# A change to a kernel

A Trainium2 kernel in raw Bass. Each change is traced through the code before it is run; then its result is given, and at the end why.

## The inputs

From the reference program:

~~~python
kernel_name = 'mk_hybrid_d1_jaxref_r8_1fccc2'
~~~

The reference program's inputs, by name, type and shape:

~~~text
L0_attn_a_x: float32 [8, 512, 128]
L0_attn_a_W_qkv: float32 [128, 3072]
L0_attn_a_RF: float32 [16, 64, 64]
L0_attn_a_W_out: float32 [1024, 128]
L0_attn_a_b_out: float32 [128]
L0_attn_b_w_qkvb: float32 [3088, 128]
L0_attn_b_w_o: float32 [128, 1024]
L0_attn_b_ln_g: float32 [128]
L0_attn_b_ln_b: float32 [128]
L0_ffn_Wr: float32 [128, 8]
L0_ffn_W1: float32 [8, 128, 512]
L0_ffn_W2: float32 [8, 512, 128]
~~~

## The kernel

This version passes the check below. Parts that the changes do not touch are left out, as marked.

~~~python
from contextlib import ExitStack
import concourse.bass as bass
from concourse import mybir
F32 = mybir.dt.float32
U32 = mybir.dt.uint32
ALU = mybir.AluOpType
ACT = mybir.ActivationFunctionType
AX_X = mybir.AxisListType.X
P = 128
BATCH, SEQ, DIM = 8, 512, 128
NT = SEQ // P
HEADS, DH = 16, 64
PAIRS = HEADS // 2
# ... lines 14 to 17 left out
EXPERTS, FF = 8, 512
FC = FF // P
TOKENS = BATCH * SEQ
SLOTS, HID_SLOTS, W1_SLOTS, W1_AHEAD = 20, 4, 6, 4
BLOCKS = 2 * TOKENS // P + EXPERTS - 1
REGION = TOKENS + P
UNUSED = EXPERTS * REGION
ROW = DIM + 2
# ... lines 26 to 37 left out
FOUR = 4
FOURS = P // FOUR
KEYS, SECOND_ONES, QUERIES, PITCH = FOUR, (T + 1) * FOUR, (T + 2) * FOUR, (2 * T + 2) * FOUR
class Kernel:
    def __init__(self, nc, ctx):
        self.nc, self.ctx = nc, ctx
        self.passed = self.sem("passed")
    def sem(self, name):
        return self.ctx.enter_context(self.nc.semaphore(name))
    def sb(self, ctx, name, shape, dt=F32):
        return ctx.enter_context(self.nc.sbuf_tensor(name, shape, dt))
    def pb(self, ctx, name, shape=(P, 512), dt=F32):
        return ctx.enter_context(self.nc.psum_tensor(name, list(shape), dt))
def wait_apart(eng, sem, value, passed):
    eng.wait_ge(sem, value)
    eng.sem_inc(passed, 1)
class LayerNorm:
    def __init__(self, K, ctx, tag, n):
# ... lines 56 to 61 left out
        self.passed = K.passed
        self.var_ready = K.sem(f"{tag}_var_ready")
        self.rstd_ready = K.sem(f"{tag}_rstd_ready")
    def statistics(self, dve, tiles, k, eps=LN_EPS, first=0):
        for n, x in enumerate(tiles):
            ins = dve.bn_stats(self.stats[:, first + n, :], x)
        ins.then_inc(self.stats_step, 1)
        wait_apart(dve, self.stats_step, 2 * k + 1, self.passed)
        for n in range(first, first + len(tiles)):
# ... lines 71 to 73 left out
        dve.tensor_scalar(self.var_eps[:, first:first + len(tiles)], self.meanvar[:, first:first + len(tiles), 1], eps, None,
                          ALU.add).then_inc(self.var_ready, 1)
    def root(self, pool, minus_half, k, first=0, last=None):
        last = self.n if last is None else last
        pool.wait_ge(self.var_ready, k + 1)
        pool.tensor_tensor(self.rstd[:, first:last], self.var_eps[:, first:last], minus_half[:, first:last], ALU.pow)\
            .then_inc(self.rstd_ready, 1)
    def apply(self, dve, tiles, outs, k, first=0):
        dve.wait_ge(self.rstd_ready, k + 1)
        for n, (x, o) in enumerate(zip(tiles, outs), first):
            ins = dve.tensor_scalar(o, x, self.meanvar[:, n, 0:1], self.rstd[:, n:n + 1], ALU.subtract, ALU.mult)
        return ins
class Router:
    STEPS = 16
    def __init__(self, K, C, ctx, tag, bank, tiles, ids, rows, more_slots=()):
        self.C, self.bank, self.tiles, self.ids, self.rows = C, bank, tiles, ids, rows
# ... lines 90 to 101 left out
        self.before = K.sb(ctx, f"{tag}_before", [P, NT, EXPERTS])
# ... lines 103 to 120 left out
        self.slot, self.earlier = slot, earlier
# ... lines 122 to 138 left out
    def choose(self, dve, r):
# ... lines 140 to 142 left out
        wait_apart(dve, self.route_step, r * self.STEPS + 1, self.ln.passed)
# ... lines 144 to 146 left out
        wait_apart(dve, self.route_step, r * self.STEPS + 2, self.ln.passed)
# ... lines 148 to 206 left out
    def root(self, pool, r):
        self.ln.root(pool, self.C["minus_half"], r)
    def send_one(self, pool, r, i):
        if i == 0:
            wait_apart(pool, self.place_ready, r + 2, self.ln.passed)
        n, k = i // 2, i % 2
        pool.indirect_dma_start(self.rows, bass.IndirectOffsetOnAxis(self.place_id[:, k, n:n + 1], 0),
                                self.sent[:, n, k, :], None).then_inc(self.sent_done[self.slot], 16)
    def send(self, pool, r):
        for i in range(2 * NT):
            self.send_one(pool, r, i)
    def sent_all(self, sp, uses):
        for sem, n in zip(self.sent_done, uses):
            wait_apart(sp, sem, n * 2 * NT * 16, self.ln.passed)
class BlockTable:
    PARTS = 4
    def __init__(self, K, C, tag, rows, scratch, bounds):
        self.C, self.rows, self.scratch, self.bounds = C, rows, scratch, bounds
# ... lines 225 to 240 left out
    def store_unused(self, sp):
        sp.dma_start(self.rows[UNUSED:UNUSED + P, :], self.C["filler"][:, :]).then_inc(self.filler_stored, 16)
    def store_tail(self, sp, e):
# ... lines 244 to 246 left out
        sp.dma_start(self.rows[bass.ds(end, P), :], self.C["filler"][:, :]).then_inc(self.filler_stored, 16)
# ... lines 248 to 256 left out
    def part(self, dve, phase, i):
# ... lines 258 to 260 left out
        if i == 0:
            self.count(dve, phase, last, filled, regions)
# ... lines 263 to 268 left out
    def count(self, dve, phase, last, filled, regions):
# ... lines 270 to 280 left out
    def limits(self, dve, phase, lo):
        rows, ends = self.n_blocks.unsqueeze(1).to_broadcast([P, EXPERTS + 1, EXPERTS]), self.ends
        self.then(dve, dve.tensor_tensor(self.upto_all, rows, self.C["below"][:, :, :], ALU.mult))
# ... lines 284 to 318 left out
def load_experts(eng, C, inp, w_in):
    for e in range(EXPERTS):
        eng.dma_start(C["w1"][:, e, :], inp["W1"][e]).then_inc(w_in, 16)
        eng.dma_start(C["w2"][:, e, :, :], inp["W2"][e].rearrange("(a p) c -> p a c", p=P)).then_inc(w_in, 16)
def store_less_last(dve, rows, done, last):
    n = rows.shape[1]
    dve.tensor_tensor(rows[:, :, 0:DIM - 1], rows[:, :, 0:DIM - 1],
                      rows[:, :, DIM - 1:DIM].to_broadcast([rows.shape[0], n, DIM - 1]), ALU.subtract).then_inc(done[0], 1)
    dve.wait_ge(done[0], done[1] + 1)
    dve.memset(rows[:, :, DIM - 1:DIM], last).then_inc(done[0], 1)
class AttentionWeights:
    FILLS = 14
    def __init__(self, K, C, A, early, later, widest, banks):
        self.C, self.A, self.banks = C, A, banks
# ... lines 333 to 351 left out
    def load_qkv(self, sp, inp):
        for sem, lo, hi in ((0, HD, 2 * HD), (1, 0, HD), (1, 2 * HD, 3 * HD)):
            sp.dma_start(self.w_qkv[:, lo:hi], inp["W_qkv"][:, lo:hi]).then_inc(self.w_in[sem], 16)
    def load_blocks(self, act, inp):
        act.wait_ge(self.ident_step, 2)
        for hh in range(2):
            rows = slice(hh * DH, (hh + 1) * DH)
            act.dma_start(self.rf_blk[rows, :, hh, :], inp["RF"].rearrange("(p e) d r -> e d p r", e=2)[hh]).then_inc(self.blk_in, 16)
            act.dma_start(self.wout_blk[rows, :, hh, :],
                          inp["W_out"].rearrange("(p e d) c -> e d p c", e=2, d=DH)[hh]).then_inc(self.blk_in, 16)
    def constants(self, pool):
        C, step = self.C, self.ident_step
# ... lines 364 to 375 left out
    def later_constants(self, pool):
        C, A, step = self.C, self.A, self.ident_step
# ... lines 378 to 382 left out
        pool.memset(A["of_head"][:, :, :], 0.0).then_inc(step, 1)
        for j in range(4):
            pool.wait_ge(step, 9 + j)
            by_head = A["of_head"][:, :, :].rearrange("p a (e r) -> p a e r", e=2)
# ... lines 387 to 390 left out
        C = self.C
# ... lines 392 to 405 left out
    def tables(self, dve):
        C = self.C
        for j in range(BLOCKS):
# ... lines 409 to 418 left out
        dve.tensor_copy(self.A["vo"][:, :, DIM], C["ident"][:, P - 1:P].to_broadcast([P, HEADS]))\
            .then_inc(self.masks_ready, 1)
    def read(self, eng, copy, n):
# ... lines 422 to 424 left out
        if kind in ("qT", "kT", "vT"):
            first = ("qT", "kT", "vT").index(kind) * PAIRS + 4 * i
            ins = copy(self.w_qkvT[:, first:first + 4, :], b[:, :].rearrange("p (a c) -> p a c", a=4))
        elif kind == "vo":
            ins = copy(self.A["vo"][:, 4 * i:4 * i + 4, 0:DIM], b[:, :].rearrange("p (a c) -> p a c", a=4))
        else:
            ins = copy(self.A[kind][:, i * 512:i * 512 + 512], b[:, :])
        ins.then_inc(self.bank_read[n % 2], 1)
    def fold(self, pe):
        pe.wait_ge(self.ident_step, 6)
        for n, (kind, i) in enumerate(self.fills):
# ... lines 436 to 438 left out
            if kind in ("qT", "kT", "vT"):
                if i == 0 and kind in ("kT", "qT"):
                    pe.wait_ge(self.w_in[0 if kind == "kT" else 1], 16 if kind == "kT" else 32)
                first = ("qT", "kT", "vT").index(kind) * PAIRS + 4 * i
                for j in range(4):
                    q = first + j
# ... lines 445 to 454 left out
            else:
                if n == 6:
                    pe.wait_ge(self.blk_in, 64)
                first = 4 * i
                self.wait_read(pe, (0 if kind == "feat_k" else 2) + i)
                for j in range(4):
                    q = first + j
# ... lines 462 to 464 left out
class MemoryWeights:
    FILLS = 9
    def __init__(self, K, C):
        self.C = C
# ... lines 469 to 472 left out
    def load(sp, C, inp):
        qkvb = inp["w_qkvb"].rearrange("(p e r) c -> e r p c", e=2, r=3 * DH + 1)
# ... lines 475 to 478 left out
        sp.dma_start(C["beta_rows"][:, 0, :], inp["w_qkvb"].rearrange("(h r) c -> h r c", h=HEADS)[:, 3 * DH, :])\
            .then_inc(C["brows_in"], 16)
        sp.dma_start(C["wo_rows"][:, :], inp["w_o"]).then_inc(C["brows_in"], 16)
# ... lines 482 to 488 left out
        C, ident = self.C, self.C["ident"]
# ... lines 490 to 502 left out
            ins.then_inc(self.bank_full, 1)
    def read(self, act, banks):
        C = self.C
        for n in range(self.FILLS):
            b = banks[n % len(banks)]
            act.wait_ge(self.bank_full, self.full0 + n + 1)
            if n < 6:
                dst, o = (C["b_qkT"], n) if n < 4 else (C["b_vT"], n - 4)
                ins = act.copy(dst[:, o * 512:o * 512 + 512], b[:, :])
            elif n == 6:
                ins = act.copy(C["b_betaT"][:, 0:HEADS], b[:, 0:HEADS])
            else:
                ins = act.copy(C["b_oT"][:, 4 * (n - 7):4 * (n - 7) + 4, :], b[:, :].rearrange("p (a c) -> p a c", a=4))
            ins.then_inc(self.bank_read, 1)
def linear_attention(K, C, A, inp, normd, rows, parts):
    nc = K.nc
    x = C["x"]
    with ExitStack() as ctx:
        xn = [K.sb(ctx, f"a_xn{i}", [P, NT, DIM]) for i in range(2)]
        xnT = [K.sb(ctx, f"a_xnT{i}", [P, SEQ]) for i in range(2)]
        phik = K.sb(ctx, "phik", [P, NT, HD])
        phiqT = [K.sb(ctx, f"phiqT{i}", [P, PAIRS, SEQ]) for i in range(2)]
        rn_wide = K.sb(ctx, "a_rn_wide", [P, PAIRS, SEQ])
        kxT = K.sb(ctx, "kxT", [P, HD])
        kv = [K.sb(ctx, f"kv{i}", [P, PAIRS, DIM + 1]) for i in range(2)]
        ksum_blk = K.sb(ctx, "ksum_blk", [P, PAIRS, 32])
        norm = K.sb(ctx, "a_norm", [P, P])
        rnorm = K.sb(ctx, "a_rnorm", [P, P])
        ln = LayerNorm(K, ctx, "a_ln", NT)
# ... lines 532 to 543 left out
        kv_done = K.sem("a_kv_done")
        kv_ready = K.sem("a_kv_ready")
        ksum_ready = K.sem("a_ksum_ready")
        norm_done = K.sem("a_norm_done")
        norm_step = K.sem("a_norm_step")
        rnorm_ready = K.sem("a_rnorm_ready")
        spread_done = K.sem("a_spread_done")
        phiq_scaled = K.sem("a_phiq_scaled")
        bias_added = K.sem("a_bias_added")
        y_done = K.sem("a_y_done")
# ... lines 554 to 572 left out
        router = Router(K, C, ctx, "f_route", t_bank, tiles, lambda t: C["part_ids"][:, t * NT:(t + 1) * NT, :],
                        rows)
        LAST = BATCH - 1
        F = ExpertLayer.FLOATS
        phik_flat = phik[:, :, :].rearrange("p n c -> p (n c)")
        phiq_flat = phiqT[LAST % 2 - 1][:, :, :].rearrange("p a n -> p (a n)")
        rn_flat = rn_wide[:, :, :].rearrange("p a n -> p (a n)")
        o, W = F["w1_now"] + F["blkT"], F["hidT"]
        wide_y = (phiq_flat.shape[1] - W) // DIM
        homes = {"w1_now": phik_flat[:, 0:F["w1_now"]], "blkT": phik_flat[:, F["w1_now"]:o], "hidT": phiq_flat[:, 0:W],
                 "blk": [rn_flat[:, u * ROW:(u + 1) * ROW] for u in range(ExpertLayer.BLOCK_SLOTS)],
                 "y": [phiq_flat[:, W + u * DIM:W + (u + 1) * DIM] for u in range(wide_y)]
                 + [phik_flat[:, o + u * DIM:o + (u + 1) * DIM] for u in range(ExpertLayer.BLOCK_SLOTS - wide_y)]}
        block_table = BlockTable(K, C, "f", rows, rn_flat[:, ExpertLayer.BLOCK_SLOTS * ROW:][:, 0:1280], ((0, A_FULL), (A_FULL, BLOCKS)))
        ffn = ExpertLayer(K, C, ctx, "f", 0, rows, parts, homes, wide_bank[0:2], ring, wide_bank[2:4])
        later = phiqT[1][:, :, :].rearrange("p a n -> p (a n)")
        weights = AttentionWeights(K, C, A, phik_flat, later, rn_flat, wide_bank + [y_bank, t_bank])
        block = ctx.enter_context(nc.Block())
        def route_slot(r):
            router.use(r % 2, r // 2)
        @block.sync
        def _(sp):
            def spread_norm(t):
                wait_apart(sp, rnorm_ready, t + 1, K.passed)
                for half in range(2 if t > 0 else 0):
                    wait_apart(sp, rn_loaded[half], 32 * t, K.passed)
                for j in range(4):
                    sp.dma_start(normd[:, j * P:(j + 1) * P], rnorm[32 * j:32 * j + HEADS, :]).then_inc(rn_stored, 16)
                wait_apart(sp, rn_stored, 64 * (t + 1), K.passed)
                if t > 0:
                    sp.wait_ge(phiq_scaled, 8 * t)
                for half in range(2):
                    for hh in range(2):
                        sp.dma_start(rn_wide[hh * DH:(hh + 1) * DH, 4 * half:4 * half + 4, :],
                                     normd.rearrange("(p e) s -> e p s", e=2)[hh, 4 * half:4 * half + 4].partition_broadcast(DH))\
                            .then_inc(rn_loaded[half], 16)
            weights.load_qkv(sp, inp)
            for t in range(BATCH):
                sp.dma_start(x_of(t), inp["x"][t].rearrange("(p g) c -> p g c", p=P)).then_inc(x_in[min(t, 2)], 16)
                if t == 1:
                    sp.dma_start(C["b_out"][:, :], inp["b_out"].partition_broadcast(P)).then_inc(x_in[2], 16)
                    sp.dma_start(C["w_r"][:, :], inp["Wr"]).then_inc(x_in[2], 16)
                    wait_apart(sp, weights.blk_in, 64, K.passed)
            sp.dma_start(C["ln_g"][:, :], inp["ln_g"].partition_broadcast(P)).then_inc(x_in[2], 16)
            sp.dma_start(C["ln_b"][:, :], inp["ln_b"].partition_broadcast(P)).then_inc(x_in[2], 16)
            MemoryWeights.load(sp, C, inp)
            sp.wait_ge(weights.masks_ready, 5)
            block_table.store_unused(sp)
            load_experts(sp, C, inp, C["w_in"][0])
            for t in range(LAST):
                spread_norm(t)
            wait_apart(sp, block_table.table_ready, 1, K.passed)
            wait_apart(sp, phiq_scaled, 8 * LAST, K.passed)
            router.sent_all(sp, (BATCH // 2 - 1, BATCH // 2 - 1))
            for j in range(BLOCKS):
                if 0 <= j - A_TAILS < EXPERTS:
                    block_table.store_tail(sp, j - A_TAILS)
                if j == A_FULL:
                    block_table.tails_stored(sp)
                    wait_apart(sp, block_table.table_ready, 2, K.passed)
                    router.sent_all(sp, (BATCH // 2, BATCH // 2))
                ffn.fetch(sp, j)
            load_first_part(sp, K, C, ffn, parts, 0)
        @block.tensor
        def _(pe):
# ... lines 638 to 645 left out
            def features(t, par, ks):
                for k in ks:
# ... lines 648 to 653 left out
                    if k < 8:
                        n, half = k // 2, k % 2
                        ins = pe.matmul(bank[:, :], xnT[par][:, n * P:(n + 1) * P],
                                        A["feat_k"][:, half * 512:half * 512 + 512], start=True, stop=True)
                    else:
                        p = k - 8
                        ins = pe.matmul(bank[:, :], A["feat_q"][:, p * P:(p + 1) * P], xnT[par][:, :], start=True, stop=True)
# ... lines 661 to 675 left out
            def keys_times_values(t, par):
                for i, (a, b, bank) in enumerate(KV_PARTS):
                    pe.wait_ge(kxT_ready, 2 * t + (1 if b <= 4 else 2))
                    for p in range(a, b):
                        for hh in range(2):
                            h = 2 * p + hh
                            o = (p - a) * (DIM + 1)
                            ins = pe.matmul(wide_bank[bank][hh * DH:(hh + 1) * DH, o:o + DIM + 1],
                                            kxT[:, h * DH:(h + 1) * DH], A["vo"][:, h, :], start=True, stop=True)
                    ins.then_inc(kv_done, 1)
            def normalizers(t, par):
# ... lines 687 to 692 left out
                ins.then_inc(norm_done, 1)
            def spread_norm(t, half):
# ... lines 695 to 699 left out
                for q in range(4):
                    for j in range(4):
                        r = slice(32 * j, 32 * j + 32)
                        ins = pe.matmul(wide_bank[j][:, q * P:(q + 1) * P], A["of_head"][r, 4 * half + q, :], rnorm[r, :],
                                        start=True, stop=True)
                ins.then_inc(spread_done, 1)
            def output(t, par, tiles_of):
                for n in tiles_of:
# ... lines 708 to 710 left out
                    ins.then_inc(y_done, 1)
            def output_by_pairs(t, par):
# ... lines 713 to 715 left out
                for p in range(PAIRS):
                    if p == PAIRS // 2:
                        pe.wait_ge(phiq_scaled, 8 * t + 8)
                    for n in range(NT):
                        ins = pe.matmul(y_of(t)[:, n * P:(n + 1) * P], phiqT[par][:, p, n * P:(n + 1) * P], kv[par][:, p, 0:DIM],
                                        start=(p == 0 and n == 0), stop=(p == PAIRS - 1 and n == NT - 1), skip_group_check=True)
                        if p == PAIRS - 1:
                            ins.then_inc(y_done, 1)
            def last_body(t, par):
                keys_times_x(t, par)
                route_slot(t - 2)
# ... lines 727 to 738 left out
            def body(t, par):
# ... lines 740 to 743 left out
                if t > 1:
                    route_slot(t - 2)
# ... lines 746 to 756 left out
                if t > 0:
                    route_slot(t - 1)
# ... lines 759 to 775 left out
            for j in range(BLOCKS):
                if j + 2 < BLOCKS:
                    ffn.turn(pe, j + 2)
                if j + 1 < BLOCKS:
                    ffn.hidden(pe, j + 1)
                ffn.output(pe, j)
                if j in (3, 5, 8):
                    route_slot(LAST - 1)
                    (router.turn, router.score, router.rank)[(3, 5, 8).index(j)](pe, LAST - 1)
                elif j in (11, 13, 16):
                    route_slot(LAST)
                    (router.turn, router.score, router.rank)[(11, 13, 16).index(j)](pe, LAST)
        @block.scalar
        def _(act):
# ... lines 790 to 797 left out
            def body(t, par):
                more = has_next(t, 1)
                if t > 1:
                    route_slot(t - 2)
# ... lines 802 to 807 left out
                for i, (a, b, bank) in enumerate(KV_PARTS):
                    act.wait_ge(kv_done, 3 * t + i + 1)
                    act.copy(kv[par][:, a:b, :], wide_bank[bank][:, 0:(b - a) * (DIM + 1)].rearrange("p (a c) -> p a c", a=b - a))\
                        .then_inc(kv_ready, 1)
                if more:
                    features(t + 1, 1 - par, range(2, 11))
                    if t > 0:
                        route_slot(t - 1)
# ... lines 816 to 819 left out
            weights.load_blocks(act, inp)
# ... lines 821 to 829 left out
            for j in range(BLOCKS):
                if j + 2 < BLOCKS:
                    ffn.turned(act, j + 2)
                if j + 1 < BLOCKS:
# ... lines 834 to 836 left out
                    router.turned(act, LAST - 1)
                elif j == 7:
                    router.exponent(act, LAST - 1)
                elif j == 11:
                    router.turned(act, LAST)
                elif j == 15:
                    router.exponent(act, LAST)
            load_first_part(act, K, C, ffn, parts, 1)
        def pace(t, i):
            if i == 1:
                return kv_done, 3 * t + 3
            if i == 2:
                return norm_done, t + 1
            return y_done, NT * (t - 1) + min(i - 2, NT)
        @block.gpsimd
        def _(pool):
            def body(t, par):
                if has_next(t, 2):
                    ln.root(pool, C["minus_half"], t + 2)
                if t > 1:
                    route_slot(t - 2)
                for i in range(2 * NT if t > 1 else 0):
                    if i and t < LAST:
                        sem, count = pace(t, i)
                        wait_apart(pool, sem, count, K.passed)
                    router.send_one(pool, t - 2, i)
                if 0 < t < LAST:
                    route_slot(t - 1)
                    router.root(pool, t - 1)
            weights.constants(pool)
            pool.wait_ge(weights.masks_ready, 4)
            ln.root(pool, C["minus_half"], 0)
            ln.root(pool, C["minus_half"], 1)
            weights.later_constants(pool)
            over_batches(body)
            router.root(pool, LAST - 1)
            for j in range(BLOCKS):
                ffn.scatter(pool, j)
                if j == 1:
                    router.root(pool, LAST)
                elif j == 10:
                    route_slot(LAST - 1)
                    router.send(pool, LAST - 1)
                elif j == 16:
                    route_slot(LAST)
                    router.send(pool, LAST)
        @block.vector
        def _(dve):
            def normalize(t, par):
                if t >= 2:
                    dve.wait_ge(kx_done, 2 * (t - 2) + 2)
                ln.apply(dve, data_tiles(t), [xn[par][:, n, 0:DATA] for n in range(NT)], t).then_inc(xn_ready, 1)
            def add_output(t):
                dve.wait_ge(y_done, NT * (t + 1))
                dve.wait_ge(bias_added, t + 1)
                dve.tensor_tensor(x_of(t), x_of(t), y_of(t)[:, :].rearrange("p (a c) -> p a c", a=NT), ALU.add)\
                    .then_inc(y_added, 1)
                dve.wait_ge(y_added, t + 1)
            def scale(t, par, half):
# ... lines 896 to 899 left out
            def scale_last(t, par, half):
                dve.wait_ge(spread_done, half + 1)
# ... lines 902 to 905 left out
            def body(t, par):
# ... lines 907 to 915 left out
                if t > 1:
                    route_slot(t - 2)
# ... lines 918 to 931 left out
                dve.wait_ge(norm_done, t + 1)
# ... lines 933 to 945 left out
                if 0 < t < LAST:
                    route_slot(t - 1)
# ... lines 948 to 974 left out
            route_slot(LAST - 1)
            router.statistics(dve, LAST - 1)
            for j in range(BLOCKS):
                if j + W1_AHEAD < BLOCKS:
                    ffn.take(dve.tensor_copy, dve, j + W1_AHEAD)
                if j == 0:
                    add_output(LAST)
                    route_slot(LAST - 1)
# ... lines 983 to 985 left out
                elif j == 4:
                    route_slot(LAST)
                    router.normalize(dve, LAST)
                elif j == 7:
                    route_slot(LAST - 1)
# ... lines 991 to 994 left out
                elif j == 15:
                    route_slot(LAST)
# ... lines 997 to 1002 left out
class ExpertLayer:
    BLOCK_SLOTS = SLOTS
    FLOATS = {"blkT": HID_SLOTS * P, "hidT": HID_SLOTS * FC * P, "w1_now": W1_SLOTS * FF}
    def __init__(self, K, C, ctx, tag, n_use, rows, parts, homes, t_bank, hid_bank, y_bank):
        self.K, self.C, self.rows, self.parts = K, C, rows, parts
        self.first, self.n_use = n_use * BLOCKS, n_use
# ... lines 1009 to 1014 left out
        self.F = C["ffn_sems"]
# ... lines 1016 to 1018 left out
    def takes(self, j):
        return (0 if self.taker(j) == "w1_copied" else self.first) + sum(self.taker(i) == self.taker(j) for i in range(j + 1))
    def slot(self, j):
        return self.first + j, j % SLOTS
    def of_pair(self, q, rounds):
        whole = sum(j % SLOTS // 2 == q for j in range(BLOCKS))
        return 16 * (self.n_use * whole + min(2 * rounds, whole))
    def fetch(self, sp, j):
        b, u = self.slot(j)
        row = sp.value_load(self.C["table"][0:1, 0, j:j + 1], min_val=0, max_val=UNUSED)
        if j >= SLOTS:
            sp.wait_ge(self.F["y_stored"][u // 2], self.of_pair(u // 2, j // SLOTS))
        sp.dma_start(self.blk[u], self.rows[bass.ds(row, P), :]).then_inc(self.F["blk_in"][u // 2], 16)
    def stored(self, sp):
        for q in range(SLOTS // 2):
            sp.wait_ge(self.F["y_stored"][q], self.of_pair(q, BLOCKS))
    def scatter(self, pool, j):
        b, u = self.slot(j)
        wait_apart(pool, self.F["y_ready"], b + 1, self.K.passed)
        pool.indirect_dma_start(self.parts, bass.IndirectOffsetOnAxis(self.blk[u][:, DIM + 1:ROW].bitcast(U32), 0),
                                self.y[u], None, bounds_check=2 * TOKENS - 1, oob_is_err=False)\
            .then_inc(self.F["y_stored"][u // 2], 16)
    def weights_loaded(self, pe):
        pe.wait_ge(self.w_in, 32 * EXPERTS)
    def turn(self, pe, j):
        b, u = self.slot(j)
        pe.wait_ge(self.F["blk_in"][u // 2], self.of_pair(u // 2, j // SLOTS + 1))
        if b >= 2:
            pe.wait_ge(self.F["blkT_ready"], b - 1)
        pe.transpose(self.t_bank[j % 2][:, 0:P], self.blk[u][:, 0:DIM], self.C["ident"][:, :]).then_inc(self.F["blkT_done"], 1)
    def hidden(self, pe, j):
        b = self.first + j
        pe.wait_ge(self.F["blkT_ready"], b + 1)
        pe.wait_ge(self.F[self.taker(j)], self.takes(j))
        if b >= 2:
            pe.wait_ge(self.F["hid_ready"], b - 1)
# ... lines 1055 to 1057 left out
        ins.then_inc(self.F["hid_done"], 1)
    def output(self, pe, j):
        b = self.first + j
        e = pe.value_load(self.C["table"][0:1, 1, j:j + 1], min_val=0, max_val=EXPERTS - 1)
        pe.wait_ge(self.F["hid_ready"], b + 1)
        if b >= 2:
            pe.wait_ge(self.F["y_ready"], b - 1)
# ... lines 1065 to 1068 left out
        ins.then_inc(self.F["y_done"], 1)
    def turned(self, act, j):
        b = self.first + j
        act.wait_ge(self.F["blkT_done"], b + 1)
        act.copy(self.blkT[:, b % HID_SLOTS, :], self.t_bank[j % 2][:, 0:P]).then_inc(self.F["blkT_ready"], 1)
    def relu(self, act, j):
        b = self.first + j
        act.wait_ge(self.F["hid_done"], b + 1)
        act.activation(self.hidT[:, b % HID_SLOTS, :, :], self.hid_bank[j % 2][:, :].rearrange("p (f n) -> p f n", f=FC),
                       ACT.Relu).then_inc(self.F["hid_ready"], 1)
    def take(self, copy, eng, j):
        b = self.first + j
        e = eng.value_load(self.C["table"][0:1, 1, j:j + 1], min_val=0, max_val=EXPERTS - 1)
        if b >= W1_SLOTS:
            eng.wait_ge(self.F["hid_done"], b - W1_SLOTS + 1)
        copy(self.w1_now[:, b % W1_SLOTS, :], self.C["w1"][:, bass.ds(e, 1), :].rearrange("p a f -> p (a f)"))\
            .then_inc(self.F[self.taker(j)], 1)
    def weigh(self, eng, j):
        b, u = self.slot(j)
        eng.wait_ge(self.F["y_done"], b + 1)
        eng.activation(self.y[u], self.y_bank[j % 2][:, 0:P], ACT.Copy, scale=self.blk[u][:, DIM:DIM + 1])\
            .then_inc(self.F["y_ready"], 1)
def load_first_part(eng, K, C, ffn, parts, k):
    ffn.stored(eng)
    wait_apart(eng, ffn.F["w1_ready"], ffn.takes(BLOCKS - 1), K.passed)
    group = parts.rearrange("(k t p g) c -> k g p t c", k=2, t=T, p=P)[k, 0]
    for half, sem in enumerate((C["first_half"], C["part_in"][0])):
        t = slice(half * T // 2, (half + 1) * T // 2)
        eng.dma_start(C["first_part"][:, k, t, :], group[:, t, :]).then_inc(sem, 16)
class FinalSum:
    SLOTS = 4
    def __init__(self, K, C, part, parts, out, part_in):
        self.x, self.part, self.parts, self.out, self.part_in = C["x"], part, parts, out, part_in
# ... lines 1102 to 1104 left out
    def load(self, sp):
        for t in range(BATCH):
            if t >= self.SLOTS:
                sp.wait_ge(self.sum_step, 2 * (t - self.SLOTS) + 2)
            for k in range(2):
                sp.dma_start(self.part[:, t % self.SLOTS, k, :, :],
                             self.parts.rearrange("(k t p g) c -> k t p g c", k=2, t=BATCH, p=P)[k, t])\
                    .then_inc(self.part_in[t % self.SLOTS], 16)
    def store(self, act):
        for t in range(BATCH):
            act.wait_ge(self.sum_step, 2 * t + 2)
            act.dma_start(self.out[t].rearrange("(p g) c -> p g c", p=P), self.x_of(t)).then_inc(self.x_stored, 16)
        act.wait_ge(self.x_stored, 16 * BATCH)
    def add(self, dve):
        for t in range(BATCH):
            dve.wait_ge(self.part_in[t % self.SLOTS], 32 * (t // self.SLOTS + 2))
            for k in range(2):
                if k:
                    dve.wait_ge(self.sum_step, 2 * t + 1)
                dve.tensor_tensor(self.x_of(t), self.x_of(t), self.part[:, t % self.SLOTS, k, :, :], ALU.add)\
                    .then_inc(self.sum_step, 1)
def delta_memory(K, C, cd, gd, inp, rows, parts, out):
    nc = K.nc
    x = C["x"]
    QH = HEADS // 4
    with ExitStack() as ctx:
        h = K.sb(ctx, "b_h", [P, 2, T, DIM])
        hT = K.sb(ctx, "b_hT", [P, 2, TOK])
        exps = K.sb(ctx, "b_exp", [P, EXPS, 512])
        kq = K.sb(ctx, "b_kq", [P, 2, FOURS, PITCH])
        gram = C["wide"][:, :].rearrange("p (a b i h) -> p a b i h", a=NTAU, b=FOUR, i=PLACES)
        last_pair = K.sb(ctx, "b_last_pair", [P, 2, P])
        outT = K.sb(ctx, "b_outT", [P, 2, T, 2, DH])
        res = outT[:, 0, :, :, :].rearrange("p t j c -> p t (j c)")
        v = K.sb(ctx, "b_v", [P, NTAU, HD])
# ... lines 1140 to 1170 left out
        S = {n: K.sem(f"b_{n}") for n in names}
# ... lines 1172 to 1182 left out
        F = ExpertLayer.FLOATS
        hT_flat = hT[:, :, :].rearrange("p a n -> p (a n)")
        homes, o = {}, 0
        for name in ("hidT", "blkT"):
            homes[name] = v_flat[:, o:o + F[name]]
            o += F[name]
# ... lines 1189 to 1192 left out
        homes["w1_now"] = kq_flat[:, 0:F["w1_now"]]
        in_hT = 2 * TOK // ROW
        kq_rest = kq_flat[:, F["w1_now"]:F["w1_now"] + (SLOTS - in_hT) * ROW]
# ... lines 1196 to 1198 left out
        router = Router(K, C, ctx, "g_route", r_bank, None, None, rows, late_sents)
        ffn = ExpertLayer(K, C, ctx, "g", 1, rows, parts, homes, (s_bank, g_bank[0]), ring[0:2], ring[2:4])
        block_table = BlockTable(K, C, "g", rows, exps[:, :, :].rearrange("p a n -> p (a n)"),
                                 ((0, B_FULL[0]), B_FULL, (B_FULL[1], BLOCKS)))
        final = FinalSum(K, C, spread[:, :, :, :, :, :].rearrange("p i h a t b -> p (i h a t b)")
                         .rearrange("p (i k g c) -> p i k g c", i=FinalSum.SLOTS, k=2, g=NT), parts, out, part_in)
        weights = MemoryWeights(K, C)
        weight_banks = ring + g_bank
        def route(r):
            m, j = r // 2, r % 2
            router.use(*((r % 2, r // 2) if r < 6 else (r - 4, 0)))
            router.tiles = lambda _: [x_tile(m, 4 * j + n) for n in range(NT)]
            router.ids = lambda _: routed_ids(m, j)
            return r
        def routes_of_mixing(m):
            return (2 * m - 2, 2 * m - 1) if m in (1, 2) else (4,) if m == NG - 1 else None
        def res_of(m):
            return late_res if m == 2 else res
        def value_bank(k):
            return ring[k % 4 if k < 8 else (k + 2) % 4]
        block = ctx.enter_context(nc.Block())
        def scale_and_add(dve, m, i):
            if i == 0:
                dve.wait_ge(S["normed"], m + 1)
                dve.tensor_tensor(res_of(m), res_of(m), C["ln_g"][:, :].unsqueeze(1).to_broadcast([P, T, DIM]), ALU.mult)\
                    .then_inc(S["scaled"], 1)
            else:
                dve.wait_ge(S["scaled"], m + 1)
                dve.wait_ge(S["shifted"], m + 1)
                dve.tensor_tensor(x_group(m), x_group(m), res_of(m), ALU.add).then_inc(S["x_ready"], 1)
        def store_products(eng, g, first):
            wait_apart(eng, S["gram_read0"], (g + 1) * PAIRS, K.passed)
            wait_apart(eng, S["gram_read1"], (g + 1) * PAIRS, K.passed)
            if g > 0:
                wait_apart(eng, S["coef_loaded"], g * 16, K.passed)
            for b in range(first, BL, 2):
                eng.dma_start(gd.rearrange("(j a b) s n -> j b s a n", j=2, b=T)[b // T, b % T],
                              gram[b // FOUR * 32 + b % FOUR:b // FOUR * 32 + 32:FOUR, :, b % FOUR, :, :]
                              .rearrange("p a i h -> p a (i h)"))\
                    .then_inc(S[f"gram_stored{first}"], 16)
        @block.sync
        def _(sp):
            def load_coef(g):
                for i in range(2):
                    wait_apart(sp, S[f"gram_stored{i}"], (g + 1) * 8 * BL, K.passed)
                if g > 0:
                    sp.wait_ge(S["mix_ready"], g)
                sp.dma_start(coef_flat[:, 0:T * ROWS], gd.rearrange("b s n -> b (s n)"))\
                    .then_inc(S["coef_loaded"], 16)
            def store_mix(m):
                sp.wait_ge(S["mix_ready"], m + 1)
                if m > 0:
                    wait_apart(sp, S["tok_loaded"], m * 32, K.passed)
                for b in range(FOUR):
                    sp.dma_start(cd[:, :, b, :], mix[b::FOUR, :, :, :].rearrange("p s t h -> p s (t h)")).then_inc(S["mix_stored"], 16)
            def load_mix(m):
                wait_apart(sp, S["mix_stored"], (m + 1) * 16 * FOUR, K.passed)
# ... lines 1256 to 1258 left out
                for j in range(2):
                    sp.dma_start(mix_tok[j * DH:(j + 1) * DH, :, :, :].rearrange("p a t h -> p a (t h)"),
                                 cd.rearrange("(j a c) s b n -> j (c s b) a n", j=2, c=T // FOUR)[j]).then_inc(S["tok_loaded"], 16)
            for g in range(1, NG):
                if g == 2:
                    wait_apart(sp, weights.bank_read, weights.read0 + weights.FILLS, K.passed)
                for k in range(2):
                    sp.dma_start(part_homes[g][:, k, :, :],
                                 parts.rearrange("(k t p g) c -> k g p t c", k=2, t=T, p=P)[k, g]).then_inc(part_in[g], 16)
# ... lines 1268 to 1274 left out
            load_experts(sp, C, inp, C["w_in"][1])
# ... lines 1276 to 1278 left out
            wait_apart(sp, block_table.table_ready, 1, K.passed)
            wait_apart(sp, S["kq_ready"], 32 * NG, K.passed)
            wait_apart(sp, S["gram_done"], PAIRS * NG, K.passed)
            wait_apart(sp, S["v_ready"], 16 * NG, K.passed)
            router.sent_all(sp, (2, 2))
            for j in range(BLOCKS):
                if j == B_FULL[0]:
                    wait_apart(sp, block_table.table_ready, 2, K.passed)
                    router.sent_all(sp, (3, 3))
                elif j == B_FULL[1]:
                    block_table.tails_stored(sp)
                    wait_apart(sp, block_table.table_ready, 3, K.passed)
# ... lines 1291 to 1296 left out
        @block.gpsimd
        def _(pool):
# ... lines 1299 to 1307 left out
            def pair_lasts(g, first, end):
                for p in range(first, end):
# ... lines 1310 to 1314 left out
            def root(r):
                router.root(pool, route(r))
            def send(r):
                router.send(pool, route(r))
            pool.memset(hT[3 * DH // 2:P, :, :], 1.0).then_inc(C["brows_less"], 1)
            pool.wait_ge(C["brows_less"], 15)
            ln.root(pool, C["minus_half"], 0, 0, T // 2)
            pool.wait_ge(ln.rstd_ready, 1)
            ln.root(pool, C["minus_half"], 1, T // 2, T)
# ... lines 1324 to 1328 left out
            ln.root(pool, C["minus_half"], 2)
            pair_last(0, 7)
            store_products(pool, 0, 1)
            ln.root(pool, C["minus_half"], 3)
# ... lines 1333 to 1335 left out
            ln.root(pool, C["minus_half"], 4)
            ln_out.root(pool, C["minus_half"], 0)
            shift(2)
            pair_lasts(2, 0, 5)
            root(0)
            pair_last(2, 5)
            root(1)
            pair_lasts(2, 6, PAIRS)
            store_products(pool, 2, 1)
            send(0)
            ln_out.root(pool, C["minus_half"], 1)
            shift(3)
            for i in range(2 * NT):
                router.send_one(pool, route(1), i)
                if i >= 4 and i % 2 == 0:
                    pair_last(3, i // 2 - 2)
            pair_lasts(3, 2, 5)
            root(2)
            pair_last(3, 5)
            root(3)
            pair_lasts(3, 6, PAIRS)
            store_products(pool, 3, 1)
            send(2)
            ln_out.root(pool, C["minus_half"], 2)
            for i in range(2 * NT):
                if i == NT:
                    root(4)
                router.send_one(pool, route(3), i)
            for i in range(2 * NT):
                if i == NT:
                    root(5)
                    ln_out.root(pool, C["minus_half"], 3)
                router.send_one(pool, route(4), i)
            for j in range(BLOCKS):
                ffn.scatter(pool, j)
                if j == 1:
                    root(6)
                elif j == 3:
                    for i in range(2 * NT):
                        if i == NT:
                            root(7)
                        router.send_one(pool, route(5), i)
                elif j == 8:
                    send(6)
                elif j == 15:
                    send(7)
        @block.tensor
        def _(pe):
            def turn(g):
                for q in range(2):
                    pe.wait_ge(S["h_ready"], g + 2 if g else q + 1)
                    for j in range(4):
                        ins = pe.transpose(ring[q][:, j * P:(j + 1) * P].rearrange("c (a j b) -> c j a b", j=2, b=T),
                                           h[:, g % 2, 4 * q + j, :], C["ident"][:, :])
                    ins.then_inc(S["hT_full"], 1)
            def values(m):
                if m == 0:
                    pe.wait_ge(S["kq_ready"], 32)
                else:
                    pe.wait_ge(S["outT_ready"], 16 * m)
# ... lines 1396 to 1412 left out
            def routing(r, step):
                if step == 0:
                    router.turn(pe, route(r))
                elif step == 1:
                    router.score(pe, route(r))
                else:
                    router.rank(pe, route(r))
            def keys_and_queries(g):
# ... lines 1421 to 1436 left out
                def products(p):
# ... lines 1438 to 1447 left out
                    wait_apart(pe, S["kq_ready"], 32 * g + 4 * p + 4, K.passed)
# ... lines 1449 to 1461 left out
            def mix_values(m):
# ... lines 1463 to 1477 left out
                for p in range(PAIRS):
# ... lines 1479 to 1498 left out
                    elif routes_of_mixing(m):
                        first, second = routes_of_mixing(m)
                        if p in (0, 1, 3):
                            routing(first, (0, 1, 3).index(p))
# ... lines 1503 to 1520 left out
            for j in range(BLOCKS):
                if j + 2 < BLOCKS:
                    ffn.turn(pe, j + 2)
                if j + 1 < BLOCKS:
# ... lines 1525 to 1529 left out
        @block.scalar
        def _(act):
# ... lines 1532 to 1549 left out
            def routing(r, step):
                if step == 0:
                    router.turned(act, route(r))
                elif step == 1:
                    router.exponent(act, route(r))
# ... lines 1555 to 1585 left out
            def mix_values(m):
                for n in range(16):
# ... lines 1588 to 1599 left out
                    elif j == 1 and routes_of_mixing(m):
                        first, second = routes_of_mixing(m)
                        if p in (0, 3):
                            routing(first, p // 3)
# ... lines 1604 to 1624 left out
            for j in range(BLOCKS):
                if j + 2 < BLOCKS:
                    ffn.turned(act, j + 2)
                if j + 1 < BLOCKS:
# ... lines 1629 to 1632 left out
                if j + W1_AHEAD < BLOCKS:
# ... lines 1634 to 1638 left out
        @block.vector
        def _(dve):
# ... lines 1641 to 1664 left out
            def unit_keys():
                r = T // 2
                first = coef[:, 1:1 + r, :, :]
                dve.tensor_tensor(first, first, rsum[:, 0:r, :].unsqueeze(2).to_broadcast([P, r, PLACES, HEADS]), ALU.mult)
# ... lines 1669 to 1758 left out
            def choose(r):
                router.choose(dve, route(r))
            def place(r):
                router.weigh(dve, route(r))
                router.placed(dve, r)
            def route_statistics(r):
                dve.wait_ge(S["x_ready"], r // 2 + 1)
                router.statistics(dve, route(r))
            def route_normalize(r):
                router.normalize(dve, route(r))
            def keys_and_queries(g):
                for n in range(32):
                    dve.wait_ge(S["exp_ready"], g * 32 + n + 1)
                    p, k = n // 4, n % 4
                    if k == 0 and p >= 2:
                        wait_apart(dve, S["gram_done"], g * PAIRS + p - 1, K.passed)
# ... lines 1775 to 1803 left out
            def residual(m):
                dve.wait_ge(S["att_done"], PAIRS * (m + 1))
                for q in range(2):
                    ins = dve.tensor_tensor(res_of(m)[:, 4 * q:4 * q + 4, :], h[:, m % 2, 4 * q:4 * q + 4, :],
                                            g_bank[q][:, :].rearrange("p (t c) -> p t c", t=4), ALU.add)
                ins.then_inc(S["att_read"], 1)
                dve.wait_ge(S["att_read"], m + 1)
# ... lines 1811 to 1815 left out
            def add_first_half(half):
# ... lines 1817 to 1822 left out
                ln.statistics(dve, [x_tile(0, n) for n in range(half * T // 2, (half + 1) * T // 2)], half, first=half * T // 2)
            def normalize_half(half):
                t = range(half * T // 2, (half + 1) * T // 2)
                ln.apply(dve, [x_tile(0, n) for n in t], [h[:, 0, n, :] for n in t], half, first=half * T // 2)\
# ... lines 1827 to 1849 left out
            residual(0)
# ... lines 1851 to 1863 left out
            residual(1)
# ... lines 1865 to 1879 left out
            residual(2)
# ... lines 1881 to 1884 left out
            output_normalize(2)
            for i in range(2):
                scale_and_add(dve, 2, i)
            route_statistics(4)
            block_table.part(dve, 0, 0)
            block_table.part(dve, 0, 1)
            route_normalize(4)
            block_table.part(dve, 0, 2)
            block_table.part(dve, 0, 3)
            choose(4)
            dve.wait_ge(C["w_in"][1], 32 * EXPERTS)
            for j in range(W1_AHEAD):
                take(j)
            place(4)
            route_statistics(5)
            residual(3)
            output_statistics(3)
            for j in range(BLOCKS):
                if j + W1_AHEAD < BLOCKS:
                    take(j + W1_AHEAD)
                if j == 0:
                    route_normalize(5)
                elif j == 2:
                    output_normalize(3)
                elif j in (3, 4):
                    scale_and_add(dve, 3, j - 3)
                elif j == 5:
                    choose(5)
                elif j == 6:
# ... lines 1914 to 1937 left out
def build(nc, a):
    inp = {"x": a["L0_attn_a_x"], "W_qkv": a["L0_attn_a_W_qkv"], "RF": a["L0_attn_a_RF"], "W_out": a["L0_attn_a_W_out"],
# ... lines 1940 to 1942 left out
    gd = nc.dram_tensor("gram_compact", [P, T, T * 2 * HEADS], F32, kind="Internal").ap()
    normd = nc.dram_tensor("norm_compact", [HEADS, SEQ], F32, kind="Internal").ap()
    cd = nc.dram_tensor("mix_compact", [FOURS, T, FOUR, T * HEADS], F32, kind="Internal").ap()
    rows = nc.dram_tensor("expert_rows", [UNUSED + P, ROW], F32, kind="Internal").ap()
    parts = nc.dram_tensor("expert_parts", [2 * TOKENS, DIM], F32, kind="Internal").ap()
    with ExitStack() as ctx:
        K = Kernel(nc, ctx)
        C = {
# ... lines 1951 to 1957 left out
            "earlier": K.sb(ctx, "earlier", [P, P]),
            "filler": K.sb(ctx, "filler", [P, ROW]),
            "part_ids": K.sb(ctx, "part_ids", [P, BATCH * NT, 2], U32),
            "block_rows": K.sb(ctx, "block_rows", [P, BLOCKS]),
# ... lines 1962 to 1971 left out
            "table": K.sb(ctx, "table", [P, 2, BLOCKS], U32),
# ... lines 1973 to 1979 left out
            "part_in": [K.sem(f"b_part_in{g}") for g in range(NG)],
            "first_half": K.sem("b_first_half"),
            "bank_full": K.sem("w_bank_full"),
            "bank_read": [K.sem("w_bank_read0"), K.sem("w_bank_read1")],
        }
        C["ffn_sems"] = {name: K.sem(f"e_{name}") for name in ("blkT_done", "blkT_ready", "w1_ready", "w1_copied", "hid_done", "hid_ready", "y_done",
                                                               "y_ready")}
        C["ffn_sems"].update({name: [K.sem(f"e_{name}{i}") for i in range(SLOTS // 2)] for name in ("blk_in", "y_stored")})
        C["b_rows"] = C["early"][:, 0:3 * HD].rearrange("p (a c) -> p a c", a=3 * PAIRS)
        C["wo_rows"] = C["early"][:, 3 * HD:4 * HD]
        C["w1"] = C["wide"][:, 0:EXPERTS * FF].rearrange("p (e f) -> p e f", e=EXPERTS)
        C["first_part"] = C["wide"][:, 0:2 * T * DIM].rearrange("p (k t c) -> p k t c", k=2, t=T)
        C["w2"] = C["wide"][:, EXPERTS * FF:2 * EXPERTS * FF].rearrange("p (e a c) -> p e a c", e=EXPERTS, a=FC)
        with ExitStack() as actx:
            A = {
                "feat_q": K.sb(actx, "feat_q", [P, HD]),
                "feat_k": K.sb(actx, "feat_k", [P, HD]),
                "vo": K.sb(actx, "vo", [P, HEADS, DIM + 1]),
                "of_head": K.sb(actx, "of_head", [P, PAIRS, P]),
            }
            linear_attention(K, C, A, inp, normd, rows, parts)
        delta_memory(K, C, cd, gd, inp, rows, parts, a["out"])
_INS = ["L0_attn_a_x", "L0_attn_a_W_qkv", "L0_attn_a_RF", "L0_attn_a_W_out", "L0_attn_a_b_out", "L0_attn_b_w_qkvb",
        "L0_attn_b_w_o", "L0_attn_b_ln_g", "L0_attn_b_ln_b", "L0_ffn_Wr", "L0_ffn_W1", "L0_ffn_W2"]
def kernel(**inputs):
    import numpy as np
    import concourse.bacc as bacc
    from concourse.bass_utils import run_bass_kernel_spmd
    nc = bacc.Bacc("TRN2", target_bir_lowering=False, num_devices=1)
    arrays, args = {}, {}
    for name in _INS:
        arr = np.ascontiguousarray(inputs[name])
        arrays[f"in_{name}"] = arr
        args[name] = nc.dram_tensor(f"in_{name}", arr.shape, mybir.dt.from_np(arr.dtype), kind="ExternalInput").ap()
    args["out"] = nc.dram_tensor("out_x", (BATCH, SEQ, DIM), F32, kind="ExternalOutput").ap()
# ... lines 2015 to 2017 left out
~~~

## The check

Each version is built for the chip and then run in the instruction-level simulator with its race detector on. The run must end, and the outputs must be finite and agree with the reference within bounds. A version can fail by a data race, a semaphore race, a deadlock, NaN or inf, wrong values, a read of memory that it has not written, or a refusal by the build. The simulator fills memory that was never written with NaN and refuses most reads of bytes that still belong to an earlier tile.

## Change 1, to the kernel above

~~~diff
--- before.py
+++ after.py
@@ -514,7 +514,7 @@
             else:
                 ins = act.copy(C["b_oT"][:, 4 * (n - 7):4 * (n - 7) + 4, :], b[:, :].rearrange("p (a c) -> p a c", a=4))
             ins.then_inc(self.bank_read, 1)
-def linear_attention(K, C, A, inp, normd, rows, parts):
+def linear_attention(K, C, A, block, inp, normd, rows, parts):
     nc = K.nc
     x = C["x"]
     with ExitStack() as ctx:
@@ -587,7 +587,6 @@
         ffn = ExpertLayer(K, C, ctx, "f", 0, rows, parts, homes, wide_bank[0:2], ring, wide_bank[2:4])
         later = phiqT[1][:, :, :].rearrange("p a n -> p (a n)")
         weights = AttentionWeights(K, C, A, phik_flat, later, rn_flat, wide_bank + [y_bank, t_bank])
-        block = ctx.enter_context(nc.Block())
         def route_slot(r):
             router.use(r % 2, r // 2)
         @block.sync
@@ -1123,7 +1122,7 @@
                     dve.wait_ge(self.sum_step, 2 * t + 1)
                 dve.tensor_tensor(self.x_of(t), self.x_of(t), self.part[:, t % self.SLOTS, k, :, :], ALU.add)\
                     .then_inc(self.sum_step, 1)
-def delta_memory(K, C, cd, gd, inp, rows, parts, out):
+def delta_memory(K, C, block, cd, gd, inp, rows, parts, out):
     nc = K.nc
     x = C["x"]
     QH = HEADS // 4
@@ -1216,7 +1215,6 @@
             return late_res if m == 2 else res
         def value_bank(k):
             return ring[k % 4 if k < 8 else (k + 2) % 4]
-        block = ctx.enter_context(nc.Block())
         def scale_and_add(dve, m, i):
             if i == 0:
                 dve.wait_ge(S["normed"], m + 1)
@@ -1990,6 +1988,7 @@
         C["w1"] = C["wide"][:, 0:EXPERTS * FF].rearrange("p (e f) -> p e f", e=EXPERTS)
         C["first_part"] = C["wide"][:, 0:2 * T * DIM].rearrange("p (k t c) -> p k t c", k=2, t=T)
         C["w2"] = C["wide"][:, EXPERTS * FF:2 * EXPERTS * FF].rearrange("p (e a c) -> p e a c", e=EXPERTS, a=FC)
+        block = ctx.enter_context(nc.Block())
         with ExitStack() as actx:
             A = {
                 "feat_q": K.sb(actx, "feat_q", [P, HD]),
@@ -1997,8 +1996,8 @@
                 "vo": K.sb(actx, "vo", [P, HEADS, DIM + 1]),
                 "of_head": K.sb(actx, "of_head", [P, PAIRS, P]),
             }
-            linear_attention(K, C, A, inp, normd, rows, parts)
-        delta_memory(K, C, cd, gd, inp, rows, parts, a["out"])
+            linear_attention(K, C, A, block, inp, normd, rows, parts)
+        delta_memory(K, C, block, cd, gd, inp, rows, parts, a["out"])
 _INS = ["L0_attn_a_x", "L0_attn_a_W_qkv", "L0_attn_a_RF", "L0_attn_a_W_out", "L0_attn_a_b_out", "L0_attn_b_w_qkvb",
         "L0_attn_b_w_o", "L0_attn_b_ln_g", "L0_attn_b_ln_b", "L0_ffn_Wr", "L0_ffn_W1", "L0_ffn_W2"]
 def kernel(**inputs):
~~~

### Trace

1. Hunks in order.
- `linear_attention` gains a `block` parameter.
- Its own `block = ctx.enter_context(nc.Block())` goes.
- `delta_memory` gains `block`.
- Its own `nc.Block()` line goes.
- `build` enters one Block on the outer `ctx`, after the views of `C` and before `actx`.
- Both calls pass it.

No instruction, shape or index changes. What goes is the block end between the layers. SBUF and PSUM tensors of layer one are still released at the end of its `with ExitStack()`, so layer two takes the same bytes.

2. Names and lifetimes. Both callees use `block` only in `@block.sync` and its four siblings. The call arguments match the new signatures in position. Semaphores come from `K.sem`, entered on `K.ctx`, so none is reused by number between layers. The Trainium skill does not say what a second `@block.sync` on one Block does; no verdict rests on it.

3. Sync queue. Does layer two's first DMA overwrite live bytes? Layer one ends with `load_first_part(sp, ...)`, whose `ffn.stored(eng)` waits for each `y_stored[q]` at `of_pair(q, BLOCKS)`. BLOCKS is 64 + 7 = 71, and slot pair 0 holds j = 0, 1, 20, 21, 40, 41, 60, 61, so 8 × 16 = 128. All 71 scatters have then landed, and each followed `y_ready`, `y_done`, `hid_ready`, `hid_done` and the weight copy. Sync is thus behind the whole expert chain; `part_homes[1]` may be written.

4. Scalar queue. It also ends in `load_first_part(act, ..., 1)`, with the same `stored` wait. Its first layer-two copies follow that.

5. GpSimd queue. It goes straight from the last `ffn.scatter(pool, 70)` to `pool.memset(hT[3 * DH // 2:P, :, :], 1.0)`. Which bytes are these? If layer two is laid from where `A` began, `b_h` is 2·8·128 = 2048 floats over `feat_q` and `feat_k` (1024 each), and `b_hT`, 2048 floats, lies within `vo` (16·129 = 2064). `vo` is read by `keys_times_values`, long before the last `y_done`. The scatter waits `y_ready` at b + 1 = 71, so TensorE has finished. In-flight scatters read `phiq_flat`, `phik_flat` and `rn_flat`, elsewhere. This memset is closed by `wait_apart(pool, self.F["y_ready"], b + 1, ...)`.

6. The same memset increments `brows_less`, which `store_less_last` may also use through `done`. Do the increments mix? The calls with `done` are left out, so this stays undecided.

7. TensorE queue. Its last act is `ffn.output(pe, 70)`. There `if b >= 2: pe.wait_ge(self.F["y_ready"], b - 1)` waits for 69, meaning blocks 0 to 68 were weighed. After it issues, ScalarE still has to run `weigh` for 69 and 70, reading `y_bank[1]` and `y_bank[0]`, which are `wide_bank[3]` and `wide_bank[2]`. Nothing printed at the end of that body waits for `y_ready` 70 or 71. The block end used to supply that.

8. What does TensorE write next? `MemoryWeights` has 9 fills through `weight_banks = ring + g_bank`. `ring[k % 4]` shows four ring banks and `g_bank[q]` two, so six distinct banks of the eight in PSUM. Layer one's two y banks fall outside them only if both land on `r_bank` and `s_bank`. The fill reads `C["b_rows"]` and `wo_rows`, loaded in layer one by `MemoryWeights.load`, so its inputs can be ready early. A bank handshake on `bank_full` and `bank_read` orders fills among themselves, not the first fills against `weigh`. The fill's waits are left out; a wait for all 15 of `brows_less` would include the memset of step 5 and so order it after the last `weigh`.

9. How bad would an overlap be? The Trainium skill's PSUM page says a TensorE write and a ScalarE read in one bank and quadrant at once is a collision, which the chip does not arbitrate. A fill issued while block 70 is weighed is such a case.

10. VectorE queue. Its layer-one loop ends without a wait for the last scatters. Its printed layer-two sums depend on loads that follow `stored`; the head of that body is left out.

11. Weighing. Sync, ScalarE and GpSimd are closed by printed waits. The open place is TensorE's first fills against the last two `weigh` reads, with `brows_less` next. No wait replaces the removed block end, so an unordered PSUM access is the likeliest first failure; a pass remains possible if the unseen waits cover it.

Verdict before the run: it fails with a data race (chance of passing: 40 in 100).

### Result

The version failed with a data race.

~~~text
PsumBankConflict: PSUM bank conflict (core 0): Activation READ(a_wide2) and the earlier PE WRITE(b_g0) both use PSUM bank 4, partitions 0-31, and nothing orders them: the earlier instruction is PE instruction #1683 and engine Activation is only synchronized with PE instructions through #1663.
Prior Instruction I-12369 :  PE Matmult out=[dt.float32@b_g0_set+384:[[512, 128], [1, 128]]] in=[dt.float32@ident_set:[[128, 128], [1, 128]], dt.float32@early_set+2432:[[4096, 128], [1, 128]]] start_tensor_calc=True stop_tensor_calc=True is_transpose=True tile_size=(128, 128) tile_position=(0, 0)  update:S[w_bank_full]++1
Current Instruction I-7146 : ACT Activation wait:S[e_y_done]>=71 out=[dt.float32@phiqT0_set+3328:[[4096, 128], [1, 128]]] in=[dt.float32@a_wide2_set:[[512, 128], [1, 128]], 0, dt.float32@a_rn_wide_set+1428:[[4096, 128], [1, 1]], 0] func=ActivationFunctionType.Copy  update:S[e_y_ready]++1
~~~

## Trying a fix

Step 7 found it: `e_y_done` >= 71 marks the `weigh` of block 70, reading `a_wide2`. PE #1683 writes `b_g0`, the same bank 4. PE's final `y_ready` wait is 69. The removed layer-one Block end had ordered them; a wait for 71 on PE must replace it.

~~~diff
--- before.py
+++ after.py
@@ -785,4 +785,5 @@
                     route_slot(LAST)
                     (router.turn, router.score, router.rank)[(11, 13, 16).index(j)](pe, LAST)
+            pe.wait_ge(ffn.F["y_ready"], BLOCKS)
         @block.scalar
         def _(act):
~~~

The wait needs all 71 layer-one `weigh` instructions, so both y banks are read before any fill. ScalarE needs no later TensorE work for them, so no cycle arises, and layer two's increments come later. The remaining risk is a second race: the left-out head of VectorE's layer-two body may write reused SBUF early, or a `brows_less` increment may mix. Those are unseen, but the printed queues otherwise look closed. Chance of passing: 70 in 100.

The patched version passed the check.

The run confirms that the TensorE wait for 71 suffices for this check, with one Block kept over both layers; the patched version was not run on a chip. It also finds no race behind the first, so the two risks named in the forecast did not show. The patch cures the fault. It gives up any overlap of layer two's first TensorE work, the earlier fills included, with layer one's last weighing.

## Why change 1 failed

The deciding rule is on the Trainium skill's PSUM page: accesses by two engines to one bank and quadrant must be ordered. Before the change, the end of layer one's own Block held TensorE back until ScalarE had finished. After it, a semaphore wait can give that order. That page has a TensorE write against a ScalarE read raising an error with wrong data, and the fill likely also overwrites block 70's columns. A chip is exposed too; not run.

The trace in hindsight. The forecast of the change was right. Steps 7 to 9 decided it, and they hold. Step 8 rested on left-out lines, the fills' waits and the bank placement. The result settles both for the fill that it names: the bank is shared, and the fill was not held behind the `brows_less` memset, which itself follows `y_ready` 71. The fill in the message is likely the fifth. Step 6's doubt about `brows_less` is settled as far as the check goes: the patched version keeps one Block and leaves those increments as they were, and it passes.

To carry over. When two blocks are merged into one, take each engine's accesses in the second part to reused memory, and check that its waits or explicit drains before each, in either part, cover the first-part accesses that conflict with it. In PSUM any two accesses by different engines to one bank and quadrant conflict; in SBUF two accesses to the same bytes do if one of them is a write.
